# A change to a kernel

A Trainium2 kernel in raw Bass. Each change is traced through the code before it is run; then its result is given, and at the end why.

## The inputs

The reference program's inputs, by name, type and shape:

~~~text
x: float32 [4, 256, 256]
fside_BxSxS_0: float32 [4, 256, 256]
cond_512: float32 [4, 64]
L0_cond_w: float32 [256]
L0_cond_u: float32 [256]
L0_ffn_Wr: float32 [256, 8]
L0_ffn_We: float32 [8, 256, 256]
L0_ffn_be: float32 [8, 256]
L1_cond_w: float32 [256]
L1_cond_u: float32 [256]
L1_ffn_Wr: float32 [8, 256]
L1_ffn_Wg: float32 [8, 176, 256]
L1_ffn_Wu: float32 [8, 176, 256]
L1_ffn_Wd: float32 [8, 256, 176]
L2_cond_w: float32 [256]
L2_cond_u: float32 [256]
L2_ffn_gate_w: float32 [256, 8]
L2_ffn_w1: float32 [8, 256, 128]
L2_ffn_b1: float32 [8, 128]
L2_ffn_w2: float32 [8, 128, 256]
L2_ffn_b2: float32 [8, 256]
L2_ffn_shared_w1: float32 [256, 256]
L2_ffn_shared_b1: float32 [256]
L2_ffn_shared_w2: float32 [256, 256]
L2_ffn_shared_b2: float32 [256]
L3_cond_w: float32 [256]
L3_cond_u: float32 [256]
L3_ffn_gate_w: float32 [60, 256]
L3_ffn_shared_gate_w: float32 [1, 256]
L3_ffn_w13: float32 [60, 352, 256]
L3_ffn_w2: float32 [60, 256, 176]
L3_ffn_se_gate_up_w: float32 [1408, 256]
L3_ffn_se_down_w: float32 [256, 704]
~~~

## The kernel

This version passes the check below. Parts that the changes do not touch are left out, as marked.

~~~python
from contextlib import ExitStack
import numpy as np
import concourse.bass as bass
from concourse import mybir
P = 128
F32 = mybir.dt.float32
BF16 = mybir.dt.bfloat16
F32R = mybir.dt.float32r
F16 = mybir.dt.float16
I32 = mybir.dt.int32
U32 = mybir.dt.uint32
ALU = mybir.AluOpType
ACT = mybir.ActivationFunctionType
AX = mybir.AxisListType
B, T, C = 4, 256, 256
N = B * T
KC = C // P
TT = N // P
HALF = 512
LAYERS = 4
SEGS = KC * B
E = 8
GCOLS = 16
I1 = 176
CAP = int(1.25 * (N * 2 / E))
# ... lines 26 to 28 left out
ISH = 704
CH3 = -(-ISH // P)
IH = I1 // 2
MAXTILES = E3 + (K3 * N - E3) // P
TILE_COLS = MAXTILES + MAXTILES % 2
RING = 6
SUMS = 6
QUOT = 3
def build(nc, t):
    with ExitStack() as ctx:
        def sb(name, shape, dt=F32):
            return ctx.enter_context(nc.sbuf_tensor(name, shape, dt))
        def sem(name):
            return ctx.enter_context(nc.semaphore(name))
# ... lines 43 to 50 left out
        with nc.sbuf_tensor("yT", [P, KC, N], F32) as yT:
# ... lines 52 to 54 left out
        identb = sb("identb", [P, P], BF16)
        tri = sb("tri", [P, 3, P], BF16)
# ... lines 57 to 94 left out
        g3 = sb("g3", [P, TT, P], BF16)
        gT = sb("gT", [P, N], BF16)
# ... lines 97 to 102 left out
        rsum_e = sb("rsum_e", [P, TT])
        oh = sb("oh", [P, K3, TT, E3], BF16)
        ex = sb("ex", [P, TT, E3 + K3])
        iota16 = sb("iota16", [P, P], F16)
# ... lines 107 to 132 left out
        w2 = [tile[0:IH, KC * 2 * I1:KC * 2 * I1 + 2 * C] for tile in weights3]
        yk = euk[:, :, :, :].rearrange("p l c (k t) -> p (l c k) t", t=C)
        fin = mix[:, :, :].rearrange("p c (k t) -> p (c k) t", t=C)
        y_tok = euk[:, 2, :, :].rearrange("p c (k t) -> p (c k) t", t=C)
        in_tile = (ekr[:, :, :].rearrange("p c n -> p (c n)").bitcast(F16)
                   .rearrange("p (k m) -> p k m", m=P))
        of_tile = (mix[:, :, :].rearrange("p c n -> p (c n)").bitcast(F16)[:, 0:K3 * TT * TILE_COLS]
                   .rearrange("p (k m) -> p k m", m=TILE_COLS))
        slots4 = (work[:, :, :, :].rearrange("p h c n -> p (h c n)")[:, 0:K3 * TT * E3]
                  .rearrange("p (k t e) -> p k t e", k=K3, e=E3))
        ps_acc = ctx.enter_context(nc.psum_tensor("ps_acc", [P, KC, N], F32))
        ps_g = ctx.enter_context(nc.psum_tensor("ps_g", [P, HALF], F32))
        ps_u = ctx.enter_context(nc.psum_tensor("ps_u", [P, HALF], F32))
        ps_w = ctx.enter_context(nc.psum_tensor("ps_w", [P, HALF], F32))
        ps_m = ctx.enter_context(nc.psum_tensor("ps_m", [P, HALF], F32))
        ps_wb = ps_w[:, :].bitcast(BF16)
        in_cond, in_w, in_kv, in_x = sem("in_cond"), sem("in_w"), sem("in_kv"), sem("in_x")
        in_const = sem("in_const")
        tf_sum, tf_sig, tf_ready = sem("tf_sum"), sem("tf_sig"), sem("tf_ready")
        dec_act, dec_ready = sem("dec_act"), sem("dec_ready")
        kmin, ek_ready, ekv_ready, ukmin, euk_ready = (sem("kmin"), sem("ek_ready"), sem("ekv_ready"),
                                                       sem("ukmin"), sem("euk_ready"))
        blank = sem("blank")
        scan_step, sum_step, m_step = sem("scan_step"), sem("sum_step"), sem("m_step")
        b1_ready = sem("b1_ready")
        x_upd, y_sig, y_ready = sem("x_upd"), sem("y_sig"), sem("y_ready")
        lg_done = sem("lg_done")
        dve_step = sem("dve_step")
        bias_in, bias_split = sem("bias_in"), sem("bias_split")
        exp_in, exp_out = sem("exp_in"), sem("exp_out")
        rank_in, rank_done = sem("rank_in"), sem("rank_done")
        gate_split, gT_ps, gT_ready = sem("gate_split"), sem("gT_ps"), sem("gT_ready")
        class Ffn:
            def __init__(self, name, chunks):
# ... lines 167 to 178 left out
                self.h_used = sem(f"{name}_h_used")
        f0, f1, f2, f3 = Ffn("f0", E), Ffn("f1", CH1), Ffn("f2", CH2), Ffn("f3", CH3)
        f0.p_ready = f0.h_ready
        y_hi_ready, y_lo_ready = sem("y_hi_ready"), sem("y_lo_ready")
# ... lines 183 to 196 left out
        block = ctx.enter_context(nc.Block())
        def over_pairs(eng, n, body, last_peeled=False):
            looped = n // 2 - (1 if last_peeled and n % 2 == 0 else 0)
            body(0, 0)
            body(1, 1)
            with eng.Fori(1, looped) as i:
                body(2 * i, 0)
                body(2 * i + 1, 1)
            for j in range(2 * looped, n):
                body(j, j % 2)
        def seg(tile, s):
            return tile.rearrange("p c (b t) -> p (c b) t", t=T)[:, bass.ds(s, 1), :].rearrange("p a t -> p (a t)")
        def three(lhs_hi, lhs_lo, rhs_hi, rhs_lo):
            return (lhs_hi, rhs_hi), (lhs_hi, rhs_lo), (lhs_lo, rhs_hi)
        def by_seq(rows):
            return rows.rearrange("p (b t) -> p b t", t=T)
        QUARTERS = [(c, h) for h in range(2) for c in range(KC)]
        def quarter(tile, c, h):
            return tile[:, c, h * HALF:(h + 1) * HALF]
        @block.sync
        def _(sp):
# ... lines 218 to 228 left out
            for part in range(3):
                r = part * GCOLS
                sp.dma_start(bias[r:r + E, 0, :], t["be"]).then_inc(bias_in, 16)
                sp.dma_start(bias[r:r + E + 1, 1, :], t["b2"]).then_inc(bias_in, 16)
            def load_chunks(f, src, width, chunks=None, used=None):
                used, per_chunk = (f.w_lo, 2) if used is None else used
                def body(j, slot):
                    if not (isinstance(j, int) and j < 2):
                        sp.wait_ge(used, per_chunk * (j - 1))
                    sp.dma_start(wring[:, slot, 0:width],
                                 src[bass.ds(j * P, P), :]).then_inc(f.w_in[slot], 16)
                if chunks is None:
                    over_pairs(sp, f.n, body)
                else:
                    for j in chunks:
                        body(j, j % 2)
            load_chunks(f0, t["we"], KC * C, used=(f0.h_used, 2))
            sp.wait_ge(f0.h_used, 2 * f0.n)
            load_chunks(f1, t["w_l1"], 3 * C)
            sp.wait_ge(f1.w_lo, 2 * f1.n)
            load_chunks(f2, t["w_l2"], 2 * C)
            sp.wait_ge(f2.w_lo, 2 * f2.n)
            load_chunks(f3, t["w_sh"], 3 * C, range(2))
            sp.wait_ge(yt_sb, 4)
            sp.dma_start(t["y_rows"].rearrange("(k p) c -> p k c", p=P), y_tok[:, :, :]).then_inc(yt_out, 16)
# ... lines 254 to 258 left out
            def load_tile(j, r):
                e = sp.value_load(te_row[0:1, bass.ds(j, 1)], min_val=0, max_val=E3 - 1)
                if not (isinstance(j, int) and j < RING):
                    sp.wait_ge(o_ps, j - (RING - 1))
                sp.dma_start(w13[r], t["w13"][bass.ds(e * P, P), :]).then_inc(w13_tile[r], 16)
                sp.dma_start(w2[r], t["w2"][bass.ds(e * IH, IH), :]).then_inc(w2_tile[r], 16)
# ... lines 265 to 270 left out
            for j in range(RING * n_loop, MAXTILES):
                load_tile(j, j % RING)
            load_chunks(f3, t["w_sh"], 3 * C, range(2, f3.n))
            with sp.Fori(0, TT) as i:
                sp.wait_ge(fin_ready, i + 1)
                sp.dma_start(t["out"][bass.ds(i * P, P), :],
                             fin[:, bass.ds(i, 1), :].rearrange("p a c -> p (a c)")).then_inc(out_done, 16)
            sp.wait_ge(out_done, 16 * TT)
        @block.tensor
        def _(pe):
            mm = nc.tensor.matmul
            pe.wait_ge(in_const, 16 * 12)
            def router(l, w, n):
                for k in range(TT):
                    if k % (TT // 2) == 0:
                        pe.wait_ge(y_ready, 4 * l + (2 if k == 0 else 4))
                    for c in range(KC):
                        last = mm(ps_m[:, k * n:(k + 1) * n], yT[:, c, k * P:(k + 1) * P], w[:, c, :],
                                  start=(c == 0), stop=(c == KC - 1))
                last.then_inc(lg_done, 1)
            def turn_gates(l):
                pe.wait_ge(gate_split, l + 1)
                for k in range(TT):
                    last = nc.tensor.transpose(ps_wb[:, k * P:(k + 1) * P], g3[:, k, :], identb[:, :])
                last.then_inc(gT_ps, 1)
                pe.wait_ge(gT_ready, l + 1)
            def add_bias(b):
                for c in range(KC):
                    for h in range(2):
                        for part in range(3):
                            mm(quarter(ps_acc, c, h), biasp[:, b, part, c * P:(c + 1) * P],
                               gT[:, h * HALF:(h + 1) * HALF], start=(part == 0), stop=False)
            def spread(f, q, row, h):
                if not (isinstance(q, int) and q < 1):
                    pe.wait_ge(f.p_ready, q)
                mm(ps_w[:, :], sel[:, bass.ds(row, 1), :].rearrange("p a m -> p (a m)"),
                   gT[:, h * HALF:(h + 1) * HALF], start=True, stop=True).then_inc(f.w_done, 1)
            router(0, routers[:, 0], E)
            turn_gates(0)
            pe.wait_ge(bias_split, 1)
            add_bias(0)
            spread(f0, 0, 0, 0)
            def layer0(e, slot):
                for h in range(2):
                    q = 2 * e + h
                    if h == 0:
                        spread(f0, q + 1, e, 1)
                    elif not (isinstance(e, int) and e == E - 1):
                        spread(f0, q + 1, e + 1, 0)
                    if h == 0:
                        pe.wait_ge(f0.w_in[slot], 8 * e + (16 - 8 * slot))
                    pe.wait_ge(f0.h_ready, q + 1)
                    for c in range(KC):
                        for k in range(KC):
                            last = mm(quarter(ps_acc, c, h), wring[:, slot, k * C + c * P:k * C + (c + 1) * P],
                                      hid0[:, h, k, :], start=False,
                                      stop=(k == KC - 1 and isinstance(e, int) and e == E - 1))
                    last.then_inc(f0.h_used, 1)
            over_pairs(pe, E, layer0, last_peeled=True)
            def gated(f, l, has_up, row_of, opening, opened):
                def down(q, j, slot, h, last_one):
                    if h == 0:
                        pe.wait_ge(f.w_hi, 2 * j + 2)
                        pe.wait_ge(f.w_lo, 2 * j + 2)
                    pe.wait_ge(f.h_ready, q + 1)
                    off = (2 if has_up else 1) * C
                    first = isinstance(j, int) and j == 0 and not opened
                    for c in range(KC):
                        cols = slice(off + c * P, off + (c + 1) * P)
                        for n, (w, x) in enumerate(three(w_hi[:, slot, cols], w_lo[:, slot, cols],
                                                         hid[:, h, 0, :], hid[:, h, 1, :])):
                            last = mm(quarter(ps_acc, c, h), w, x, start=first and n == 0,
                                      stop=last_one and n == 2)
                    last.then_inc(f.h_used, 1)
                def up(ps, off, slot, h):
                    for k in range(KC):
                        cols = slice(off + k * P, off + (k + 1) * P)
                        for n, (w, x) in enumerate(three(w_hi[:, slot, cols], w_lo[:, slot, cols],
                                                         quarter(y_hi, k, h), quarter(y_lo, k, h))):
                            last = mm(ps[:, :], w, x, start=(k == 0 and n == 0), stop=(k == KC - 1 and n == 2))
                    return last
                def body(j, slot):
                    for h in range(2):
                        q = 2 * j + h
                        start = isinstance(q, int) and q < 1
                        if h == 0:
                            pe.wait_ge(f.w_hi, 2 * j + 1)
                            pe.wait_ge(f.w_lo, 2 * j + 1)
                        if isinstance(j, int) and j == 0:
                            pe.wait_ge(y_hi_ready, 4 * l - 2 + 2 * h)
                            pe.wait_ge(y_lo_ready, 4 * l - 2 + 2 * h)
                        if not start:
                            pe.wait_ge(f.g_read, q)
                        up(ps_g, 0, slot, h).then_inc(f.g_done, 1)
                        if has_up:
                            if not start:
                                pe.wait_ge(f.u_read, q)
                            up(ps_u, C, slot, h).then_inc(f.u_done, 1)
                        if start:
                            opening()
                        spread(f, q, row_of(j), h)
                        if not start:
                            down(q - 1, j if h else j - 1, slot if h else 1 - slot, 1 - h,
                                 isinstance(q, int) and q == 2 * f.n - 1)
                n = f.n
                over_pairs(pe, n, body, last_peeled=True)
                down(2 * n - 1, n - 1, (n - 1) % 2, 1, True)
            def open_layer1():
                for k in range(2):
                    pe.wait_ge(rank_in, k + 1)
                    for place, kind in ((1, 0), (2, 2)):
                        last = mm(ps_m[:, (2 * place + k) * TT * E:(2 * place + k + 1) * TT * E],
                                  tri[:, kind, :], oh[:, k, :, 0:E], start=True, stop=True)
                last.then_inc(rank_done, 1)
                turn_gates(1)
            router(1, routers[:, 1], E)
            gated(f1, 1, True, lambda j: j + E, open_layer1, False)
            def open_layer2():
                turn_gates(2)
                add_bias(1)
            router(2, routers[:, 2], E)
            gated(f2, 2, False, lambda j: j + (E + CH1), open_layer2, True)
            router(3, router3, E3 + 1)
            for k in range(TT):
                for c in range(KC):
                    last = nc.tensor.transpose(ps_acc[:, k // 4, (k % 4) * C + c * P:(k % 4) * C + (c + 1) * P],
                                               yT[:, c, k * P:(k + 1) * P], ident[:, :])
                if k % 2:
                    last.then_inc(yt_ps, 1)
            for k in range(K3):
                pe.wait_ge(rank_in, 3 + k)
                for ps, kind in ((ps_g, 1), (ps_u, 2)):
                    last = mm(ps[:, 0:TT * E3], tri[:, kind, :], oh[:, k, :, :].rearrange("p t e -> p (t e)"),
                              start=(k == 0), stop=(k == K3 - 1))
            last.then_inc(rank_done, 1)
            for k in range(K3 * TT):
                pe.wait_ge(onehots, k + 1)
                last = mm(ps_m[:, 0:TILE_COLS], in_tile[:, k, :], of_tile[:, k, :], start=(k == 0),
                          stop=(k == K3 * TT - 1))
            last.then_inc(tok_ps, 1)
            pe.wait_ge(tok_ready, 1)
            xt_bank = [ps_acc[:, 0, 0:C], ps_acc[:, 0, HALF:HALF + C]]
            gu_bank = [ps_acc[:, 1, 0:2 * I1], ps_acc[:, 1, HALF:HALF + 2 * I1]]
            ht_bank = [ps_g[0:IH, 0:2 * P], ps_u[0:IH, 0:2 * P]]
            o_bank = [ps_w[:, 0:C], ps_m[:, 0:C]]
            def known(j, least):
                return isinstance(j, int) and j < least
            def turn_x(j, r, lap):
                pe.wait_ge(x_tile[r], 16 * lap + 16)
                if not known(j, 2):
                    pe.wait_ge(xt_sb, j - 1)
                for c in range(KC):
                    last = nc.tensor.transpose(xt_bank[r % 2][:, c * P:(c + 1) * P],
                                               xg[:, r, c * P:(c + 1) * P], ident[:, :])
                last.then_inc(xt_ps, 1)
            def gate_up(j, r, lap):
                pe.wait_ge(w13_tile[r], 16 * lap + 16)
                pe.wait_ge(xt_sb, j + 1)
                if not known(j, 2):
                    pe.wait_ge(h_sb, j - 1)
                for c in range(KC):
                    last = mm(gu_bank[r % 2], xgT[:, r % 2, c * P:(c + 1) * P],
                              w13[r][:, c * 2 * I1:(c + 1) * 2 * I1], start=(c == 0), stop=(c == KC - 1))
                last.then_inc(gu_ps, 1)
            def turn_h(j, r):
                pe.wait_ge(h_sb, j + 1)
                if not known(j, 2):
                    pe.wait_ge(ht_sb, j - 1)
                for c in range(2):
                    last = nc.tensor.transpose(ht_bank[r % 2][:, c * P:(c + 1) * P],
                                               h3[:, r % 2, c * IH:(c + 1) * IH], ident[:, :])
                last.then_inc(ht_ps, 1)
            def down3(j, r, lap):
                pe.wait_ge(w2_tile[r], 16 * lap + 16)
                pe.wait_ge(ht_sb, j + 1)
                if not known(j, 2):
                    pe.wait_ge(o_sb, j - 1)
                for c in range(2):
                    last = mm(o_bank[r % 2], hT3[:, r % 2, c * P:(c + 1) * P],
                              w2[r][:, c * C:(c + 1) * C], start=(c == 0), stop=(c == 1))
                last.then_inc(o_ps, 1)
            def tile_step(j, r, lap):
                static = isinstance(j, int)
                if not static or j + 1 < MAXTILES:
                    turn_x(j + 1, (r + 1) % RING, lap + (r + 1) // RING)
                if not static or j < MAXTILES:
                    gate_up(j, r, lap)
                if not static or 0 <= j - 2 < MAXTILES:
                    down3(j - 2, (r - 2) % RING, lap - (r < 2))
                if not static or 0 <= j - 1 < MAXTILES:
                    turn_h(j - 1, (r - 1) % RING)
# ... lines 462 to 470 left out
            def open_shared():
                pe.wait_ge(o_sb, MAXTILES)
                turn_gates(3)
            pe.wait_ge(ht_sb, MAXTILES)
            gated(f3, 3, True, lambda j: E + CH1 + CH2, open_shared, False)
            for k in range(TT):
                if k % (TT // 2) == 0:
# ... lines 478 to 480 left out
                for c in range(KC):
                    last = nc.tensor.transpose([ps_g, ps_u][k % 2][:, c * P:(c + 1) * P],
                                               xT[:, c, k * P:(k + 1) * P], ident[:, :])
                last.then_inc(xo_ps, 1)
        @block.scalar
        def _(act):
# ... lines 487 to 496 left out
            for c in range(KC):
                act.wait_ge(ek_ready, c + 1)
                nc.scalar.copy(by_seq(ekr[:, c, :]), by_seq(ek[:, c, :])[:, :, ::-1]).then_inc(ek_ready, 1)
            def exp_euk(l):
                act.wait_ge(ukmin, l + 1)
                fn(euk[:, l], euk[:, l], ACT.Exp).then_inc(euk_ready, 1)
            exp_euk(0)
            def input_sigmoid(l):
                if l == 0:
                    act.wait_ge(in_x, 16)
                for n, (c, h) in enumerate(QUARTERS):
                    if l:
                        act.wait_ge(x_upd, 4 * (l - 1) + n + 1)
                    fn(quarter(yT, c, h), quarter(xT, c, h), ACT.Sigmoid).then_inc(y_sig, 1)
            def softmax_exp(n, tile):
                act.wait_ge(exp_in, n)
                fn(tile, tile, ACT.Exp).then_inc(exp_out, 1)
            def copy_gT(l):
                act.wait_ge(gT_ps, l + 1)
                nc.scalar.copy(gT[:, :], ps_wb).then_inc(gT_ready, 1)
            def split_w(f, j, slot, width, down):
                cols = slice(width - C, width) if down else slice(0, width - C)
                if not down:
                    act.wait_ge(f.w_in[slot], 8 * j + (16 - 8 * slot))
                if not (isinstance(j, int) and j < 2):
                    act.wait_ge(f.h_used if down else (f.u_done if width == 3 * C else f.g_done), 2 * j - 2)
                nc.scalar.copy(w_hi[:, slot, cols], wring[:, slot, cols]).then_inc(f.w_hi, 1)
            def split_in(l, f, width):
                split_w(f, 0, 0, width, False)
                for n, (c, h) in enumerate(QUARTERS):
                    act.wait_ge(y_ready, 4 * l + n + 1)
                    nc.scalar.copy(quarter(y_hi, c, h), quarter(yT, c, h)).then_inc(y_hi_ready, 1)
                split_w(f, 0, 0, width, True)
                split_w(f, 1, 1, width, False)
                split_w(f, 1, 1, width, True)
            def activate(f, func, bias_of, skip_u, width):
                def body(j, slot):
                    if bias_of:
                        nc.scalar.copy(b1_col[:, slot:slot + 1], b1[:, bass.ds(j, 1)]).then_inc(b1_ready, 1)
                    for h in range(2):
                        q = 2 * j + h
                        act.wait_ge(f.g_done, q + 1)
                        if not (isinstance(q, int) and q < 2):
                            act.wait_ge(f.p_ready if skip_u else f.u_read, q - 1)
                        kw = {}
                        if bias_of:
                            act.wait_ge(b1_ready, j + 1)
                            kw = {"bias": b1_col[:, slot:slot + 1]}
                        fn(act_h[:, h, :], ps_g[:, :], func, **kw).then_inc(f.g_read, 1)
                        if not (isinstance(j, int) and not 2 <= j + 1 < f.n):
                            split_w(f, j + 1, 1 - slot, width, h == 1)
                        act.wait_ge(f.p_ready, q + 1)
                        if not (isinstance(q, int) and q < 2):
                            act.wait_ge(f.h_used, q - 1)
                        nc.scalar.copy(hid[:, h, 0, :], prod_h[:, h, :]).then_inc(f.h_hi, 1)
                over_pairs(act, f.n, body, last_peeled=True)
            input_sigmoid(0)
            softmax_exp(1, small[:, 0, :])
            copy_gT(0)
            for l in range(1, LAYERS):
                exp_euk(l)
            input_sigmoid(1)
            split_in(1, f1, 3 * C)
            softmax_exp(2, ex[:, :, 0:E + 2])
            copy_gT(1)
            activate(f1, ACT.Silu, False, False, 3 * C)
            input_sigmoid(2)
            act.wait_ge(f1.h_used, 2 * f1.n)
            split_in(2, f2, 2 * C)
            softmax_exp(3, small[:, 0, :])
            copy_gT(2)
            activate(f2, ACT.Gelu, True, True, 2 * C)
            input_sigmoid(3)
            for k in range(4):
                act.wait_ge(yt_ps, k + 1)
                nc.scalar.copy(y_tok[:, 2 * k:2 * k + 2, :].rearrange("p k c -> p (k c)"),
                               ps_acc[:, k // 2, (k % 2) * HALF:(k % 2 + 1) * HALF]).then_inc(yt_sb, 1)
            act.wait_ge(f2.h_used, 2 * f2.n)
            split_in(3, f3, 3 * C)
            act.wait_ge(sgate_in, 1)
            fn(gates[:, :, 0], small[:, 7, :], ACT.Sigmoid).then_inc(sgate_out, 1)
            softmax_exp(4, ex[:, :, :])
            xt_bank = [ps_acc[:, 0, 0:C], ps_acc[:, 0, HALF:HALF + C]]
            gu_bank = [ps_acc[:, 1, 0:2 * I1], ps_acc[:, 1, HALF:HALF + 2 * I1]]
            o_bank = [ps_w[:, 0:C], ps_m[:, 0:C]]
            def tile_step(j, r, lap):
                static = isinstance(j, int)
                if not static or 0 <= j - 3 < MAXTILES:
                    act.wait_ge(o_sb, j - 2)
                    act.dma_start(t["o_rows"][bass.ds((j - 3) * P, P), :],
                                  o3[:, (r - 3) % RING, :]).then_inc(o_tile[(r - 3) % RING], 16)
                if not static or j + 1 < MAXTILES:
                    act.wait_ge(xt_ps, j + 2)
                    if not (static and j + 1 < 2):
                        act.wait_ge(gu_ps, j)
                    nc.scalar.copy(xgT[:, (r + 1) % 2, :], xt_bank[(r + 1) % 2]).then_inc(xt_sb, 1)
                if not static or j < MAXTILES:
                    act.wait_ge(gu_ps, j + 1)
                    if not (static and j < 2):
                        act.wait_ge(h_sb, j - 1)
                    fn(sg3[:, r % 2, :], gu_bank[r % 2][:, 0:I1], ACT.Silu).then_inc(sg_sb, 1)
                if not static or 0 <= j - 2 < MAXTILES:
                    act.wait_ge(o_ps, j - 1)
                    if not (static and j - 2 < RING):
                        act.wait_ge(o_tile[(r - 2) % RING], 16 * lap - 16 * (r < 2))
                    nc.scalar.copy(o3[:, (r - 2) % RING, :], o_bank[r % 2]).then_inc(o_sb, 1)
            act.wait_ge(xt_ps, 1)
            act.wait_ge(tok_ready, 1)
            nc.scalar.copy(xgT[:, 0, :], xt_bank[0]).then_inc(xt_sb, 1)
            for j in range(2 * RING):
                tile_step(j, j % RING, j // RING)
            n_loop = (MAXTILES - 1) // RING
            with act.Fori(2, n_loop) as i:
                for r in range(RING):
                    tile_step(RING * i + r, r, i)
            for j in range(RING * n_loop, MAXTILES + 3):
                tile_step(j, j % RING, j // RING)
            copy_gT(3)
            activate(f3, ACT.Silu, False, False, 3 * C)
        @block.gpsimd
        def _(pool):
            for tile, value in ((bias, 0.0), (g3, 0.0), (gates, 1.0), (ones60, 1.0)):
                nc.gpsimd.memset(tile[:], value).then_inc(blank, 1)
            def own_wait(semaphore, count):
                pool.wait_ge(semaphore, count)
                pool.nop(nofuse=True)
            def sums(l, s, par):
                g = SEGS * l + s
                tt = nc.gpsimd.tensor_tensor
                if not (isinstance(g, int) and g == 0):
                    own_wait(sum_step, SUMS * g)
                tt(now_d[:, :], seg(euk[:, l], s), seg(ek, s), ALU.subtract).then_inc(sum_step, 1)
                own_wait(sum_step, SUMS * g + 1)
                tt(now_n[:, :], now_d[:, :], seg(kv, s), ALU.mult).then_inc(sum_step, 1)
                pool.wait_ge(scan_step, 4 * g + 2)
                tt(nf[:, par, :], nf[:, par, :], nb[:, par, :], ALU.add).then_inc(sum_step, 1)
                pool.wait_ge(sum_step, SUMS * g + 3)
                tt(nf[:, par, :], nf[:, par, :], now_n[:, :], ALU.add).then_inc(sum_step, 1)
                pool.wait_ge(scan_step, 4 * g + 4)
                tt(df[:, par, :], df[:, par, :], db[:, par, :], ALU.add).then_inc(sum_step, 1)
                pool.wait_ge(sum_step, SUMS * g + 5)
                tt(df[:, par, :], df[:, par, :], now_d[:, :], ALU.add).then_inc(sum_step, 1)
            def lo_w(f, j, slot, width, down):
                cols = slice(width - C, width) if down else slice(0, width - C)
                pool.wait_ge(f.w_hi, 2 * j + (2 if down else 1))
                nc.gpsimd.tensor_tensor(w_lo[:, slot, cols], wring[:, slot, cols],
                                        w_hi[:, slot, cols].bitcast(F32), ALU.subtract).then_inc(f.w_lo, 1)
            def lo_in(l, f, width):
                lo_w(f, 0, 0, width, False)
                pool.wait_ge(lg_done, l + 1)
                if l == 3:
                    pool.wait_ge(yt_ps, 4)
                for n, (c, h) in enumerate(QUARTERS):
                    pool.wait_ge(y_hi_ready, 4 * (l - 1) + n + 1)
                    nc.gpsimd.tensor_tensor(quarter(y_lo, c, h), quarter(yT, c, h),
                                            quarter(y_hi, c, h).bitcast(F32), ALU.subtract).then_inc(y_lo_ready, 1)
                lo_w(f, 0, 0, width, True)
                lo_w(f, 1, 1, width, False)
                lo_w(f, 1, 1, width, True)
            def layer(l, f, width, l_mix):
                lo_in(l, f, width)
                def body(j, slot):
                    peeled = isinstance(j, int)
                    def split(down=False):
                        if not (peeled and not 2 <= j + 1 < f.n):
                            lo_w(f, j + 1, 1 - slot, width, down)
                    split()
                    if not (peeled and not 2 <= j < SEGS + 2):
                        sums(l_mix, j - 2, slot)
                    split(True)
                over_pairs(pool, f.n, body, last_peeled=True)
# ... lines 668 to 682 left out
            def gather(j, r):
                if not (isinstance(j, int) and j < RING):
                    pool.wait_ge(xt_ps, j - RING + 1)
                nc.gpsimd.tensor_copy(tok_col[:, r:r + 1], tok_i[:, bass.ds(j, 1)]).then_inc(tcol, 1)
                pool.wait_ge(tcol, j + 1)
                pool.nop(nofuse=True)
                nc.gpsimd.indirect_dma_start(
                    xg[:, r, :], None, t["y_rows"],
                    bass.IndirectOffsetOnAxis(ap=tok_col[:, r:r + 1], axis=0)).then_inc(x_tile[r], 16)
# ... lines 692 to 701 left out
            def gather_back(k):
                if k >= 4:
                    pool.wait_ge(yk_in[k % 4], 16 * K3)
                for c in range(K3):
                    nc.gpsimd.indirect_dma_start(
                        yk[:, k * K3 + c, :], None, t["o_rows"],
                        bass.IndirectOffsetOnAxis(ap=slot_i[:, c * TT + k:c * TT + k + 1], axis=0)
                    ).then_inc(yk_in[k % 4], 16)
# ... lines 710 to 716 left out
        def _(dve):
            v = nc.vector
            n_steps = [0]
            def link(ins):
                n_steps[0] += 1
                ins.then_inc(dve_step, 1)
                dve.wait_ge(dve_step, n_steps[0])
            def go(ins):
                n_steps[0] += 1
                ins.then_inc(dve_step, 1)
            def split(hi, mid, lo, whole, rest, done):
                link(v.tensor_copy(hi, whole))
                link(v.tensor_tensor(rest, whole, hi, ALU.subtract))
                link(v.tensor_copy(mid, rest))
                link(v.tensor_tensor(rest, rest, mid, ALU.subtract))
                v.tensor_copy(lo, rest).then_inc(done, 1)
            dve.wait_ge(in_cond, 16)
            v.tensor_reduce(tf[:, :], cond[:, :, :], AX.X, ALU.add).then_inc(tf_sum, 1)
            dve.wait_ge(in_kv, 16)
            for c in range(KC):
                v.tensor_scalar(ek[:, c, :], kv[:, c, :], 30.0, None, ALU.min).then_inc(kmin, 1)
            dve.wait_ge(in_w, 16)
            def exponent(l):
                for c in range(KC):
                    ins = v.tensor_scalar(euk[:, l, c], kv[:, c], wu[:, 1, l, c:c + 1], 30.0, ALU.add, ALU.min)
                ins.then_inc(ukmin, 1)
            exponent(0)
            dve.wait_ge(tf_sig, 1)
            go(v.tensor_scalar(tfhalf[:, :], tf[:, :], 0.5, 0.5, ALU.mult, ALU.add))
            link(v.tensor_scalar(tfout[:, :], tf[:, :], 0.2, 0.8, ALU.mult, ALU.add))
            dve.wait_ge(dec_act, 2)
            for l in range(LAYERS):
# ... lines 749 to 760 left out
            def scans(l, s, par, between=None):
                g = SEGS * l + s
                if not (isinstance(g, int) and g < 2):
                    dve.wait_ge(m_step, QUOT * (g - 1))
                dec = decay[:, l, bass.ds(s, 1)].to_broadcast([P, T])
                for n, (out, src) in enumerate(((nf[:, par, :], ekv), (nb[:, par, ::-1], ekvr),
                                                (df[:, par, :], ek), (db[:, par, ::-1], ekr))):
                    if n == 2 and between is not None:
                        between()
                    v.tensor_tensor_scan(out, dec, seg(src, s), 0.0, ALU.mult, ALU.add).then_inc(scan_step, 1)
            def quotient(l, s, par, between=None):
                g = SEGS * l + s
                dve.wait_ge(sum_step, SUMS * (g + 1))
                v.tensor_scalar(df[:, par, :], df[:, par, :], 1e-8, None, ALU.max).then_inc(m_step, 1)
                if between is not None:
                    between()
                dve.wait_ge(m_step, QUOT * g + 1)
                v.reciprocal(rden[:, par, :], df[:, par, :]).then_inc(m_step, 1)
                dve.wait_ge(m_step, QUOT * g + 2)
                v.scalar_tensor_tensor(seg(mix, s), nf[:, par, :], tfout8[:, bass.ds(s, 1)], rden[:, par, :],
                                       ALU.mult, ALU.mult).then_inc(m_step, 1)
            scans(0, 0, 0)
            scans(0, 1, 1)
            with dve.Fori(0, SEGS // 2 - 1) as i:
                for par in range(2):
                    quotient(0, 2 * i + par, par)
                    scans(0, 2 * i + (2 + par), par)
            for par in range(2):
                quotient(0, SEGS - 2 + par, par)
            def input_of(l, prev):
                for n, (c, h) in enumerate(QUARTERS):
                    if prev is not None:
                        dve.wait_ge(prev.h_used, 2 * prev.n - 1 + h)
                        v.tensor_tensor(quarter(xT, c, h), quarter(xT, c, h), quarter(ps_acc, c, h),
                                        ALU.add).then_inc(x_upd, 1)
                dve.wait_ge(m_step, QUOT * SEGS * (l + 1))
                for n, (c, h) in enumerate(QUARTERS):
                    dve.wait_ge(y_sig, 4 * l + n + 1)
                    v.tensor_tensor(quarter(yT, c, h), quarter(yT, c, h), quarter(mix, c, h),
                                    ALU.mult).then_inc(y_ready, 1)
            def top8(values):
                for k in range(TT):
                    (go if k < TT - 1 else link)(v.max(mx[:, k, :], values[:, k, :]))
            def top8_index(values):
                for k in range(TT):
                    (go if k < TT - 1 else link)(v.max_index(ix[:, k, :], mx[:, k, :], values[:, k, :]))
            def one_hots(choices, n_exp, count):
                link(v.tensor_copy(ixf[:, 0:choices, :], ix[:, :, 0:choices].rearrange("p t k -> p k t")))
                for k in range(choices):
                    count(v.tensor_tensor(
                        oh[:, k, :, 0:n_exp], iota[:, 0:n_exp].unsqueeze(1).broadcast_to([P, TT, n_exp]),
                        ixf[:, k, :].unsqueeze(2).broadcast_to([P, TT, n_exp]), ALU.is_equal))
            def split_gates(l, n):
                split(g3[:, :, 0:n], g3[:, :, GCOLS:GCOLS + n], g3[:, :, 2 * GCOLS:2 * GCOLS + n],
                      gates[:, :, 0:n], r1[:, :, 0:n], gate_split)
            def weigh(out, k, w, n_exp):
                return v.tensor_tensor(out, oh[:, k, :, 0:n_exp], w.unsqueeze(2).broadcast_to([P, TT, n_exp]),
                                       ALU.mult)
            def route_top2(l, n_exp_round):
                dve.wait_ge(lg_done, l + 1)
                link(v.tensor_copy(lg[:, :, 0:E], ps_m[:, 0:TT * E].rearrange("p (k e) -> p k e", e=E)))
                top8(lg[:, :, 0:E])
                v.tensor_tensor(small[:, 0, :], mx[:, :, 1], mx[:, :, 0], ALU.subtract).then_inc(exp_in, 1)
                top8_index(lg[:, :, 0:E])
                one_hots(2, E, link)
                dve.wait_ge(exp_out, n_exp_round)
                link(v.tensor_scalar(small[:, 1, :], small[:, 0, :], 1.0, None, ALU.add))
                link(v.reciprocal(small[:, 2, :], small[:, 1, :]))
                link(v.tensor_tensor(small[:, 3, :], small[:, 0, :], small[:, 2, :], ALU.mult))
                go(weigh(r1[:, :, 0:E], 0, small[:, 2, :], E))
                link(weigh(r2[:, :, 0:E], 1, small[:, 3, :], E))
                link(v.tensor_tensor(gates[:, :, 0:E], r1[:, :, 0:E], r2[:, :, 0:E], ALU.add))
                split_gates(l, E + 1)
            def softmax_in(n_exp, choices):
                top = mx[:, :, 0:1]
                go(v.tensor_tensor(ex[:, :, 0:n_exp], lg[:, :, 0:n_exp], top.broadcast_to([P, TT, n_exp]),
                                   ALU.subtract))
                v.tensor_tensor(ex[:, :, n_exp:n_exp + choices], mx[:, :, 0:choices],
                                top.broadcast_to([P, TT, choices]), ALU.subtract).then_inc(exp_in, 1)
            def softmax_out(n_exp, choices, first, n_exp_round):
                dve.wait_ge(exp_out, n_exp_round)
                link(v.tensor_reduce(sum_e[:, :], ex[:, :, 0:n_exp], AX.X, ALU.add))
                link(v.reciprocal(rsum_e[:, :], sum_e[:, :]))
                link(v.tensor_tensor(small[:, first:first + choices, :],
                                     ex[:, :, n_exp:n_exp + choices].rearrange("p t k -> p k t"),
                                     rsum_e[:, :].unsqueeze(1).broadcast_to([P, choices, TT]), ALU.mult))
            def mix_part(l, s, slot, part, between=None):
                (scans if part == 0 else quotient)(l, s, slot, between)
# ... lines 849 to 858 left out
            def weigh_input(e, slot):
                for h in range(2):
                    q = 2 * e + h
                    dve.wait_ge(f0.w_done, q + 1)
                    if not (isinstance(q, int) and q < 2):
                        dve.wait_ge(f0.h_used, q - 1)
                    v.tensor_tensor(hid0[:, h, :, :], yT[:, :, h * HALF:(h + 1) * HALF],
                                    ps_w[:, :].unsqueeze(1).broadcast_to([P, KC, HALF]),
                                    ALU.mult).then_inc(f0.h_ready, 1)
                    mix_part(1, e, slot, h)
            over_pairs(dve, E, weigh_input)
            def gated_units(f, has_up, l_mix, combining=False):
                def body(j, slot, extra, i=None):
                    for h in range(2):
                        q = 2 * j + h
                        dve.wait_ge(f.g_read, q + 1)
                        src = act_h[:, h, :]
                        if not (isinstance(q, int) and q < 2):
                            dve.wait_ge(f.h_ready, q - 1)
                        if has_up:
                            dve.wait_ge(f.u_done, q + 1)
                            v.tensor_tensor(prod_h[:, h, :], act_h[:, h, :], ps_u[:, :], ALU.mult).then_inc(f.u_read, 1)
                            dve.wait_ge(f.u_read, q + 1)
                            src = prod_h[:, h, :]
                        dve.wait_ge(f.w_done, q + 1)
                        v.tensor_tensor(prod_h[:, h, :], src, ps_w[:, :], ALU.mult).then_inc(f.p_ready, 1)
                        def lo_part():
                            dve.wait_ge(f.h_hi, q + 1)
                            v.tensor_tensor(hid[:, h, 1, :], prod_h[:, h, :], hid[:, h, 0, :].bitcast(F32),
                                            ALU.subtract).then_inc(f.h_ready, 1)
                        if extra is None:
                            lo_part()
                        elif combining:
                            combine(2 * j + (h - 4), 2 * slot + h, i, lo_part)
                        else:
                            mix_part(l_mix, extra, slot, h, lo_part)
# ... lines 895 to 906 left out
            top8_index(lg[:, :, 0:E])
            one_hots(2, E, lambda ins: ins.then_inc(rank_in, 1))
            softmax_out(E, 2, 3, 2)
            dve.wait_ge(rank_done, 1)
            n1 = 2 * TT * E
            by_e = "p (k e) -> p e k"
# ... lines 913 to 934 left out
            top8_index(lg[:, :, 0:E3])
            one_hots(K3, E3, lambda ins: ins.then_inc(rank_in, 1))
            softmax_in(E3, K3)
            dve.wait_ge(rank_done, 2)
            link(v.tensor_copy(tot[:, :].rearrange("p (e k) -> p e k", e=E3),
                               ps_u[:, 0:TT * E3].rearrange("p (k e) -> p e k", e=E3)))
# ... lines 941 to 967 left out
            dve.wait_ge(tok_ps, 1)
            v.tensor_copy(tok_i[:, 0:TILE_COLS], ps_m[:, 0:TILE_COLS]).then_inc(tok_ready, 1)
            softmax_out(E3, K3, 0, 4)
            dve.wait_ge(sgate_out, 1)
# ... lines 972 to 974 left out
            def tile_step(j, r):
                static = isinstance(j, int)
                if not static or j < MAXTILES:
                    dve.wait_ge(sg_sb, j + 1)
                    if not (static and j < 2):
                        dve.wait_ge(ht_ps, j - 1)
                    v.tensor_tensor(h3[:, r % 2, :], sg3[:, r % 2, :], gu_bank[r % 2][:, I1:2 * I1],
                                    ALU.mult).then_inc(h_sb, 1)
                if not static or 0 <= j - 1 < MAXTILES:
                    dve.wait_ge(ht_ps, j)
                    if not (static and j - 1 < 2):
                        dve.wait_ge(o_ps, j - 2)
                    v.tensor_copy(hT3[:, (r - 1) % 2, :], ht_bank[(r - 1) % 2]).then_inc(ht_sb, 1)
# ... lines 988 to 993 left out
            for j in range(3 + RING * n_loop, MAXTILES + 1):
                tile_step(j, j % 2)
            def combine(k, place, lap, between):
                out = fin[:, bass.ds(k, 1), :].rearrange("p a c -> p (a c)")
                for c in range(K3):
# ... lines 999 to 1002 left out
                    if c == 0:
                        dve.wait_ge(yk_in[place], 16 * K3 * lap)
                        ins = v.tensor_scalar(out, rows, w, None, ALU.mult)
                    else:
# ... lines 1007 to 1010 left out
            for c, h in QUARTERS:
                dve.wait_ge(f3.h_used, 2 * CH3 - 1 + h)
                v.tensor_tensor(quarter(xT, c, h), quarter(xT, c, h), quarter(ps_acc, c, h),
                                ALU.add).then_inc(x_final, 1)
            for k in range(TT):
                dve.wait_ge(xo_ps, k + 1)
                v.tensor_tensor(fin[:, k, :], fin[:, k, :], [ps_g, ps_u][k % 2][:, 0:C], ALU.add).then_inc(fin_ready, 1)
def kernel(**inputs):
    import ml_dtypes
# ... lines 1020 to 1022 left out
    def channel_major(x):
        return np.ascontiguousarray(x.reshape(-1, KC, P).transpose(2, 1, 0))
    def lhs(w):
        return w.reshape(-1, P, KC, P).transpose(0, 3, 2, 1).reshape(-1, P, C)
    def padded(w, rows):
        out = np.zeros((rows, w.shape[1]), w.dtype)
        out[:w.shape[0]] = w
        return out
# ... lines 1031 to 1039 left out
    def cols(w):
        return w.reshape(KC, P, -1).transpose(1, 0, 2)
# ... lines 1042 to 1045 left out
    tri = np.stack([-1.0 * (q[:, None] > q), -1.0 * (q[:, None] >= q), np.ones((P, P))], 1).astype(bf16)
# ... lines 1047 to 1055 left out
    arrays = {
# ... lines 1057 to 1059 left out
        "iota": np.tile(q.astype(f32), (P, 1)), "pcol": q.astype(f32)[:, None],
        "scanmask1": np.tile((np.arange(E * n1) % n1 > 0).astype(f32), (P, 1)),
        "scanmask3": np.tile((np.arange(E3 * n3) % n3 > 0).astype(f32), (P, 1)),
        "tbl8": np.tile((P * np.arange(TT)).astype(f32), (P, 1)),
# ... lines 1064 to 1074 left out
    t = {k: nc.dram_tensor(f"in_{k}", v.shape, mybir.dt.from_np(v.dtype), kind="ExternalInput").ap()
         for k, v in arrays.items()}
    t["out"] = nc.dram_tensor("out", (N, C), F32, kind="ExternalOutput").ap()
    t["te"] = nc.dram_tensor("tile_experts", (P, 1), I32, kind="Internal").ap()
    t["y_rows"] = nc.dram_tensor("y_rows", (N, C), F32, kind="Internal").ap()
    t["o_rows"] = nc.dram_tensor("o_rows", (MAXTILES * P, C), F32, kind="Internal").ap()
# ... lines 1081 to 1084 left out
~~~

## The check

Each version is built for the chip and then run in the instruction-level simulator with its race detector on. The run must end, and the outputs must be finite and agree with the reference within bounds. A version can fail by a data race, a semaphore race, a deadlock, NaN or inf, wrong values, a read of memory that it has not written, or a refusal by the build. The simulator fills memory that was never written with NaN and refuses most reads of bytes that still belong to an earlier tile.

## Change 1, to the kernel above

~~~diff
--- before.py
+++ after.py
@@ -292,11 +292,12 @@
                 pe.wait_ge(gate_split, l + 1)
                 for k in range(TT):
                     last = nc.tensor.transpose(ps_wb[:, k * P:(k + 1) * P], g3[:, k, :], identb[:, :])
-                last.then_inc(gT_ps, 1)
-                pe.wait_ge(gT_ready, l + 1)
-            def add_bias(b):
-                for c in range(KC):
-                    for h in range(2):
+                    if k % (TT // 2) == TT // 2 - 1:
+                        last.then_inc(gT_ps, 1)
+            def add_bias(l, b):
+                for h in range(2):
+                    pe.wait_ge(gT_ready, 2 * l + h + 1)
+                    for c in range(KC):
                         for part in range(3):
                             mm(quarter(ps_acc, c, h), biasp[:, b, part, c * P:(c + 1) * P],
                                gT[:, h * HALF:(h + 1) * HALF], start=(part == 0), stop=False)
@@ -308,7 +309,7 @@
             router(0, routers[:, 0], E)
             turn_gates(0)
             pe.wait_ge(bias_split, 1)
-            add_bias(0)
+            add_bias(0, 0)
             spread(f0, 0, 0, 0)
             def layer0(e, slot):
                 for h in range(2):
@@ -368,6 +369,8 @@
                             up(ps_u, C, slot, h).then_inc(f.u_done, 1)
                         if start:
                             opening()
+                        if isinstance(j, int) and j == 0:
+                            pe.wait_ge(gT_ready, 2 * l + h + 1)
                         spread(f, q, row_of(j), h)
                         if not start:
                             down(q - 1, j if h else j - 1, slot if h else 1 - slot, 1 - h,
@@ -375,19 +378,17 @@
                 n = f.n
                 over_pairs(pe, n, body, last_peeled=True)
                 down(2 * n - 1, n - 1, (n - 1) % 2, 1, True)
-            def open_layer1():
-                for k in range(2):
-                    pe.wait_ge(rank_in, k + 1)
-                    for place, kind in ((1, 0), (2, 2)):
-                        last = mm(ps_m[:, (2 * place + k) * TT * E:(2 * place + k + 1) * TT * E],
-                                  tri[:, kind, :], oh[:, k, :, 0:E], start=True, stop=True)
-                last.then_inc(rank_done, 1)
-                turn_gates(1)
             router(1, routers[:, 1], E)
-            gated(f1, 1, True, lambda j: j + E, open_layer1, False)
+            for k in range(2):
+                pe.wait_ge(rank_in, k + 1)
+                for place, kind in ((1, 0), (2, 2)):
+                    last = mm(ps_m[:, (2 * place + k) * TT * E:(2 * place + k + 1) * TT * E],
+                              tri[:, kind, :], oh[:, k, :, 0:E], start=True, stop=True)
+            last.then_inc(rank_done, 1)
+            gated(f1, 1, True, lambda j: j + E, lambda: turn_gates(1), False)
             def open_layer2():
                 turn_gates(2)
-                add_bias(1)
+                add_bias(2, 1)
             router(2, routers[:, 2], E)
             gated(f2, 2, False, lambda j: j + (E + CH1), open_layer2, True)
             router(3, router3, E3 + 1)
@@ -512,8 +513,10 @@
                 act.wait_ge(exp_in, n)
                 fn(tile, tile, ACT.Exp).then_inc(exp_out, 1)
             def copy_gT(l):
-                act.wait_ge(gT_ps, l + 1)
-                nc.scalar.copy(gT[:, :], ps_wb).then_inc(gT_ready, 1)
+                for h in range(2):
+                    act.wait_ge(gT_ps, 2 * l + h + 1)
+                    nc.scalar.copy(gT[:, h * HALF:(h + 1) * HALF],
+                                   ps_wb[:, h * HALF:(h + 1) * HALF]).then_inc(gT_ready, 1)
             def split_w(f, j, slot, width, down):
                 cols = slice(width - C, width) if down else slice(0, width - C)
                 if not down:
@@ -529,7 +532,7 @@
                 split_w(f, 0, 0, width, True)
                 split_w(f, 1, 1, width, False)
                 split_w(f, 1, 1, width, True)
-            def activate(f, func, bias_of, skip_u, width):
+            def activate(l, f, func, bias_of, skip_u, width):
                 def body(j, slot):
                     if bias_of:
                         nc.scalar.copy(b1_col[:, slot:slot + 1], b1[:, bass.ds(j, 1)]).then_inc(b1_ready, 1)
@@ -543,6 +546,8 @@
                             act.wait_ge(b1_ready, j + 1)
                             kw = {"bias": b1_col[:, slot:slot + 1]}
                         fn(act_h[:, h, :], ps_g[:, :], func, **kw).then_inc(f.g_read, 1)
+                        if isinstance(q, int) and q == 0:
+                            copy_gT(l)
                         if not (isinstance(j, int) and not 2 <= j + 1 < f.n):
                             split_w(f, j + 1, 1 - slot, width, h == 1)
                         act.wait_ge(f.p_ready, q + 1)
@@ -558,14 +563,12 @@
             input_sigmoid(1)
             split_in(1, f1, 3 * C)
             softmax_exp(2, ex[:, :, 0:E + 2])
-            copy_gT(1)
-            activate(f1, ACT.Silu, False, False, 3 * C)
+            activate(1, f1, ACT.Silu, False, False, 3 * C)
             input_sigmoid(2)
             act.wait_ge(f1.h_used, 2 * f1.n)
             split_in(2, f2, 2 * C)
             softmax_exp(3, small[:, 0, :])
-            copy_gT(2)
-            activate(f2, ACT.Gelu, True, True, 2 * C)
+            activate(2, f2, ACT.Gelu, True, True, 2 * C)
             input_sigmoid(3)
             for k in range(4):
                 act.wait_ge(yt_ps, k + 1)
@@ -611,8 +614,7 @@
                     tile_step(RING * i + r, r, i)
             for j in range(RING * n_loop, MAXTILES + 3):
                 tile_step(j, j % RING, j // RING)
-            copy_gT(3)
-            activate(f3, ACT.Silu, False, False, 3 * C)
+            activate(3, f3, ACT.Silu, False, False, 3 * C)
         @block.gpsimd
         def _(pool):
             for tile, value in ((bias, 0.0), (g3, 0.0), (gates, 1.0), (ones60, 1.0)):
@@ -788,16 +790,20 @@
             for par in range(2):
                 quotient(0, SEGS - 2 + par, par)
             def input_of(l, prev):
-                for n, (c, h) in enumerate(QUARTERS):
+                def add(n, c, h):
                     if prev is not None:
                         dve.wait_ge(prev.h_used, 2 * prev.n - 1 + h)
                         v.tensor_tensor(quarter(xT, c, h), quarter(xT, c, h), quarter(ps_acc, c, h),
                                         ALU.add).then_inc(x_upd, 1)
-                dve.wait_ge(m_step, QUOT * SEGS * (l + 1))
-                for n, (c, h) in enumerate(QUARTERS):
+                def multiply(n, c, h):
                     dve.wait_ge(y_sig, 4 * l + n + 1)
                     v.tensor_tensor(quarter(yT, c, h), quarter(yT, c, h), quarter(mix, c, h),
                                     ALU.mult).then_inc(y_ready, 1)
+                dve.wait_ge(m_step, QUOT * SEGS * (l + 1))
+                for half in range(2):
+                    for step in (add, multiply):
+                        for n in (2 * half, 2 * half + 1):
+                            step(n, *QUARTERS[n])
             def top8(values):
                 for k in range(TT):
                     (go if k < TT - 1 else link)(v.max(mx[:, k, :], values[:, k, :]))
~~~

### Trace

1. Hunks in order.
- `turn_gates`: `gT_ps` now rises at k=3 and k=7, two per layer; the trailing wait on `gT_ready` goes. Touches `ps_wb`, a bf16 view of `ps_w`.
- `add_bias(l, b)`: h is now the outer loop, with `pe.wait_ge(gT_ready, 2 * l + h + 1)` per half. Touches the four `ps_acc` banks and `gT`.
- The layer 0 call becomes `add_bias(0, 0)`.
- `gated.body`: for j == 0 a wait on `gT_ready` at 2l+h+1 precedes `spread`.
- The rank matmuls into `ps_m` move ahead of `gated(f1, ...)`; the opening becomes `turn_gates(1)`. Layer 2 calls `add_bias(2, 1)`.
- `copy_gT`: two half copies, each waiting one `gT_ps` count and raising `gT_ready` once.
- `activate` takes l and calls `copy_gT(l)` after the q=0 activation; the three separate calls for layers 1 to 3 go.
- `input_of`: the `m_step` wait comes first, then add, multiply, add, multiply by halves.

2. Counts of the gate semaphores. Layer l raises `gT_ps` to 2l+1 and 2l+2. ACT waits `2 * l + h + 1`: 1, 2 for layer 0, then 3, 4, then 5, 6, then 7, 8. `gT_ready` climbs the same way, all from ACT. PE waits 1, 2 in `add_bias(0, 0)`, 3, 4 in f1, 5, 6 in layer 2 (repeated in its body), 7, 8 in f3. The numbers agree, and each semaphore has one incrementing engine, so the semaphore question ends here.

3. Which memory do the two halves share? `ps_w` is `[P, HALF]` F32, 512 x 4 = 2048 bytes per partition. `ps_wb` is those bytes as 1024 bf16 columns. Transposes k=0..3 fill columns 0:512, bytes 0:1024; k=4..7 fill bytes 1024:2048. Both halves therefore lie in one 2 KiB bank, over all four quadrants.

4. Can ACT read that bank while PE writes it? At k=3, `last.then_inc(gT_ps, 1)` brings `gT_ps` to 1 in layer 0. ACT, parked at `act.wait_ge(gT_ps, 1)`, then runs `nc.scalar.copy(gT[:, 0:512], ps_wb[:, 0:512])`. PE has no wait between k=3 and k=4 and continues with transposes 4..7 into bytes 1024:2048. No semaphore orders these writes with that read. The Trainium skill's PSUM page says a TensorE write with a ScalarE read of one bank and quadrant collides even at disjoint columns, and that the hardware does not arbitrate. The old code raised `gT_ps` once, after k=7, so the copy began with the bank quiet. This is an unordered bank conflict, in every layer starting with layer 0.

5. What replaces the removed wait at the other end, before `ps_w` is rewritten? Layer 0: `add_bias(0, 0)` reaches h=1 and waits `gT_ready` at 2, so both halves are copied before `spread(f0, 0, 0, 0)` writes `ps_w[:, :]`. Closed there. Layer 2: `open_layer2` calls `add_bias(2, 1)`, which waits 5 and 6 before the spread. Closed too.

6. Layer 1 has no bias. The opening is only `turn_gates(1)`; then for h=0 PE waits `gT_ready` at 2·1+0+1 = 3. That count is met by the first half copy. Next comes `spread(f, 0, ...)`; q=0 skips the `p_ready` wait, and `mm(ps_w[:, :], ..., start=True)` writes all 512 fp32 columns, bytes 0:2048. ACT's second copy, reading bytes 1024:2048 of the same bank, raises `gT_ready` to 4, which PE awaits only at h=1. The spread can overwrite transposes 4..7 before or while they are copied. This is a true overlap of bytes, not just a shared bank. Layer 3 repeats it with 7 against 8.

7. Do the moved rank matmuls deadlock? They wait `rank_in` at 1 and 2, from `one_hots(2, E, ...)` on DVE, which precedes `dve.wait_ge(rank_done, 1)`. The DVE lines before it are partly left out. The printed ones need the logits from `router(1)`, already issued by PE. ACT's `split_in(1, ...)` does not need PE's f1 work, since j=0 and j=1 skip the reuse wait. No cycle is seen. The columns of `ps_m` they write are 128:384, as before.

8. Does the later `copy_gT` block? ACT now needs `g_done` 1 first. PE issues `up(ps_g, ...)` before the opening, so `g_done` rises without `gT_ready`. In layer 1, `gate_split` needs `rank_done`, which is now raised earlier. In f3, `open_shared` waits `o_sb` at MAXTILES, which ACT's tile steps raise before `activate(3, ...)`. No wait closes a circle.

9. Does overwriting `gT` meet an older reader? A `gT_ps` raise comes from a PE transpose issued after the prior layer's spreads, and the Trainium skill's TensorE page says MATMULs complete in program order. So the earlier reads of `gT` are finished. Within a layer, half 1 of `gT` is read only after the even count: `add_bias` h=1, or spread q=1.

10. `input_of` by halves. For l=1, the adds for n=0,1 wait `f0.h_used` at 15; ACT's `input_sigmoid(1)` waits `x_upd` 1 and 2 and gives `y_sig` 5 and 6, which the multiplies for n=0,1 await. Then n=2,3 wait 16. `QUARTERS` lists h=0 first, so the order of `x_upd` and `y_ready` is unchanged. The `m_step` wait covers quotients that DVE itself issued earlier, so its new place cannot block. Each quarter of `ps_acc` is its own bank, so reading h=0 while PE works on h=1 is clear.

11. Weighing. The semaphore totals and deadlock questions close. Two faults remain on `ps_w`: ACT's first half copy is unordered with transposes 4..7 in the same bank, met first in layer 0 and repeated in each layer; and in layers 1 and 3 the first spread overwrites the half that ACT still has to copy. The values could be damaged as well, but with the race detector on the unordered access should be reported first. The forecast is a data race.

Verdict before the run: it fails with a data race (chance of passing: 4 in 100).

### Result

The version failed with a data race.

~~~text
PsumBankConflict: PSUM bank conflict (core 0): Activation READ(ps_w) and the earlier PE WRITE(ps_w) both use PSUM bank 6, partitions 0-31, and nothing orders them: the earlier instruction is PE instruction #24 and engine Activation is only synchronized with PE instructions through #20.
Prior Instruction I-614 :  PE Matmult out=[dt.bfloat16@ps_w_set+896:[[1024, 128], [1, 128]]] in=[dt.bfloat16@identb_set:[[128, 128], [1, 128]], dt.bfloat16@g3_set+896:[[1024, 128], [1, 128]]] start_tensor_calc=True stop_tensor_calc=True is_transpose=True tile_size=(128, 128) tile_position=(0, 0)  update:S[gT_ps]++1
Current Instruction I-2146 : ACT TensorCopy wait:S[gT_ps]>=1 out=[dt.bfloat16@gT_set:[[1024, 128], [1, 512]]] in=[dt.bfloat16@ps_w_set:[[1024, 128], [1, 512]]]  update:S[gT_ready]++1
~~~

## Trying a fix

Step 4 found this, and step 6 its companion. The Activation READ is the first half copy, `gT_ps`>=1; PE instruction #24 is transpose k=7 (offset 896), while #20 is k=3. Both touch bank 6. The second half needs its own bank, `ps_m`, which also clears step 6's spread.

~~~diff
--- before.py
+++ after.py
@@ -147,4 +147,5 @@
         ps_m = ctx.enter_context(nc.psum_tensor("ps_m", [P, HALF], F32))
         ps_wb = ps_w[:, :].bitcast(BF16)
+        ps_mb = ps_m[:, :].bitcast(BF16)
         in_cond, in_w, in_kv, in_x = sem("in_cond"), sem("in_w"), sem("in_kv"), sem("in_x")
         in_const = sem("in_const")
@@ -292,5 +293,6 @@
                 pe.wait_ge(gate_split, l + 1)
                 for k in range(TT):
-                    last = nc.tensor.transpose(ps_wb[:, k * P:(k + 1) * P], g3[:, k, :], identb[:, :])
+                    last = nc.tensor.transpose([ps_wb, ps_mb][k // (TT // 2)][:, k * P:(k + 1) * P],
+                                               g3[:, k, :], identb[:, :])
                     if k % (TT // 2) == TT // 2 - 1:
                         last.then_inc(gT_ps, 1)
@@ -517,5 +519,5 @@
                     act.wait_ge(gT_ps, 2 * l + h + 1)
                     nc.scalar.copy(gT[:, h * HALF:(h + 1) * HALF],
-                                   ps_wb[:, h * HALF:(h + 1) * HALF]).then_inc(gT_ready, 1)
+                                   [ps_wb, ps_mb][h][:, h * HALF:(h + 1) * HALF]).then_inc(gT_ready, 1)
             def split_w(f, j, slot, width, down):
                 cols = slice(width - C, width) if down else slice(0, width - C)
~~~

Transposes 4..7 and the second copy now use `ps_m`, so neither the first copy nor the first spread meets them. Counts stay the same, and no PSUM is added. `gate_split` follows the printed logit reads, and `o_sb` at MAXTILES guards layer 3. The next router writes `ps_m` after PE has seen both copies. The risk is a left-out layer 1 read of rank results after `gate_split`; the gates likely need those results first. Chance of passing: 85 in 100.

The patched version passed the check.

The pass confirms that the bank 6 conflict is gone; the patched version was not run on a chip. The patch cures the fault: it adds no wait and keeps the half copies and their counts. It gives up only `ps_m` as free space until the second half is copied. Both turned halves and both copies go through the patched lines, so no other printed place needs mending. The forecast's "likely" rested on left-out layer 1 lines; no race was reported there.

## Why change 1 failed

The deciding rule is in the message and in the Trainium skill's PSUM page: two engines may not use one bank and quadrant at once, disjoint columns included. The skill says the hardware does not arbitrate, raises an error and can return wrong read data, so a run on a chip could end with an error or wrong values too where the two accesses overlap in time (not run). Before the change, the single increment after k=7 kept PE's earlier writes before the copy, and PE's wait on `gT_ready` kept its next write to the bank after it.

The trace in hindsight. Step 4 decided it, on the layout that step 3 had worked out, and both hold.

Step 6's second fault, the first spread of layers 1 and 3 overwriting transposes 4..7 before their copy, is real by the code, but no run showed it. The patched version lacks it: those transposes lie in `ps_m`, and the spread into `ps_w` follows the count that the first copy raises.

Steps 7 and 8 rested partly on left-out DVE lines for `rank_in` and `gate_split`; the passing run of the patched version, which keeps those hunks, settles their deadlock doubts in the simulator.

To carry over. When a hand-over from TensorE to a PSUM reader is split into parts with an earlier semaphore count, check that what TensorE writes after that count lies in another bank or another quadrant, or waits for the copy, since disjoint columns of one bank and quadrant still conflict. Check too that the next writer of a bank and quadrant waits for the copy of every part that lies there.
